# A change to a kernel

A Trainium2 kernel in raw Bass. Each change is traced through the code before it is run; then its result is given, and at the end why.

## The inputs

From the reference program:

~~~python
kernel_name = 'mk_conv_preact_d2_conv_nhwc384_r2_5b3025'
~~~

The reference program's inputs, by name, type and shape:

~~~text
x: float32 [16, 56, 56, 192]
L0_conv_A: float32 [192, 192]
L0_conv_Bm: float32 [192, 192]
L0_conv_Cm: float32 [192, 192]
L0_conv_ln1_w: float32 [192]
L0_conv_ln1_b: float32 [192]
L0_conv_ln2_w: float32 [192]
L0_conv_ln2_b: float32 [192]
L0_conv_W1: float32 [192, 768]
L0_conv_b1: float32 [768]
L0_conv_W2: float32 [768, 192]
L0_conv_b2: float32 [192]
L1_conv_qkv_w: float32 [576, 192]
L1_conv_qkv_b: float32 [576]
L1_conv_proj_w: float32 [192, 192]
L1_conv_proj_b: float32 [192]
L1_conv_rpb_table: float32 [169, 12]
~~~

## The kernel

This version passes the check below. Parts that the changes do not touch are left out, as marked.

~~~python
from contextlib import ExitStack
import numpy as np
import concourse.bass as bass
from concourse import mybir
fp32 = mybir.dt.float32
f32r = mybir.dt.float32r
ALU = mybir.AluOpType
ACT = mybir.ActivationFunctionType
AX = mybir.AxisListType
IMGS, SIDE, C = 16, 56, 192
WS = 7
CELLS = SIDE // WS
WINS = CELLS * CELLS
T = WS * WS
SHIFT = 3
GROUPS, CG = 32, C // 32
HID = 4 * C
# ... lines 18 to 25 stand in the diff
NTOK = TPC * P
FT = HID // P
STEPS = T * CHUNKS
GN_EPS = LN_EPS = 1e-5
UNITS = CELLS * IMGS
SLOT = 64
UP = CELLS // 2
# ... lines 33 to 35 left out
def upto(engine, semaphore, count):
    if isinstance(count, int) and count <= 0:
        return
    engine.wait_ge(semaphore, count)
def build(nc, x, A, Bm, Cm, ln1, ln2, W1, b1, W2, b2,
          qkvT, qkv_b, projT, proj_b, rpb, block_mean, identity, head_masks, onehot, shift_mask, out):
    top = ExitStack()
    def sem(name):
# ... lines 44 to 50 stand in the diff
        blockm = keep("blockm", [P, P])
        neg_half = keep("neg_half", [P, 256])
        acc_x = keep("acc_x", [P, NT, C])
        acc_x2 = keep("acc_x2", [P, NT, C])
        class Split:
            def __init__(self, ctx, name, cols):
                self.parts = [ctx.enter_context(nc.sbuf_tensor(f"{name}_{k}", [P, cols], f32r))
                              for k in ("a_hi", "a_lo", "b_hi", "b_lo")]
            def terms(self, data_hi, data_lo, cols, pick=lambda t: t):
                a_hi, a_lo, b_hi, b_lo = (w[:, cols] for w in self.parts)
                da, db, dl = pick(data_hi[:, 0, :]), pick(data_hi[:, 1, :]), pick(data_lo[:, :])
                return (a_hi, da), (a_hi, dl), (a_lo, da), (b_hi, db), (b_lo, db)
        with ExitStack() as ctx:
            def sb(name, shape, dt=fp32, where=ctx):
                return where.enter_context(nc.sbuf_tensor(name, shape, dt))
            def ps(name, shape, where=ctx):
                return where.enter_context(nc.psum_tensor(name, shape, fp32))
            R1 = sb("R1", [P, NT, C])
            M1 = sb("M1", [P, NT, C])
            W_B, W_A, W_C = (Split(ctx, name, C) for name in ("wB", "wA", "wC"))
# ... lines 71 to 77 left out
            with ExitStack() as pre:
# ... lines 79 to 100 left out
                def _(sp):
                    for k in range(NT):
                        if k >= 2:
                            sp.wait_ge(s_bn, k - 1)
                        sp.dma_start(xs[k % 2][:, :, :], x[k]).then_inc(s_xs[k % 2], 16)
                @block.scalar
                def _(act):
                    for dst, src in ((ident[:, :], identity), (blockm[:, :], block_mean),
# ... lines 109 to 111 left out
                        act.dma_start(dst, src).then_inc(s_w, 16)
                    for raw, src in ((raw_B, Bm), (raw_A, A), (raw_C, Cm), (raw_1, W1)):
                        act.dma_start(raw[:, :, :], src.rearrange("(k p) n -> p k n", p=P)).then_inc(s_w, 16)
# ... lines 115 to 134 left out
                def _(dve):
                    fold = [0]
                    def link(ins):
                        fold[0] += 1
                        ins.then_inc(s_fold, 1)
                        dve.wait_ge(s_fold, fold[0])
# ... lines 141 to 150 left out
                    dve.wait_ge(s_bn, NT)
# ... lines 152 to 166 left out
                    dve.scalar_tensor_tensor(out=gvar[:, :], in0=ps_h[:, 256:512], scalar=0.5,
                                             in1=gshift[:, :], op0=ALU.mult, op1=ALU.subtract).then_inc(s_tab, 1)
# ... lines 169 to 177 left out
                def _(pe):
                    pe.wait_ge(s_w, 16 * WEIGHT_LOADS)
                    rows = (P, CB)
# ... lines 181 to 194 left out
            xn = [sb(f"xn{b}", [P, TPC, C]) for b in range(2)]
# ... lines 196 to 223 left out
            s_t1, s_xh, s_xl = sem("xn_transposed"), sem("xn_hi_ready"), sem("xn_lo_ready")
# ... lines 225 to 246 left out
            def _(sp):
                def slot(t, c):
# ... lines 249 to 254 left out
                    if there(n - 1):
# ... lines 256 to 258 left out
                        sp.wait_ge(s_init, 1)
                        sp.wait_ge(s_x1, n)
                        for q in range(2):
# ... lines 262 to 277 left out
                            for src, dst in parts:
                                sp.dma_start(dst, src).then_inc(s_st[d], 16)
                slots(sp, slot)
                for d in range(2):
                    sp.wait_ge(s_st[d], STORES * T)
            @block.scalar
            def _(act):
# ... lines 285 to 288 left out
                def slot(t, c):
                    n = CHUNKS * t + c
                    if there(n + 1):
# ... lines 292 to 294 left out
                        for k, rows in enumerate((P, CB)):
                            last = act.activation(h_hi[d][0:rows, k, :], ps_h[0:rows, k, :], ACT.Identity,
                                                  bias=hbias[0:rows, k:k + 1])
                        last.then_inc(s_hh, 1)
                    if there(n):
                        for f in range(FT):
# ... lines 301 to 303 left out
                            act.activation(gT[:, f, :], ps_g[:, f % 2, :], ACT.Gelu,
                                           bias=b1f[:, f:f + 1]).then_inc(s_gelu, 1)
                    if there(n + 2):
                        act.wait_ge(s_t1, n + 3)
                        upto(act, s_scan, n + 1)
                        upper_parts(xn_hi[c], ps_h).then_inc(s_xh, 1)
# ... lines 310 to 314 left out
            def _(pool):
# ... lines 316 to 319 left out
                def slot(t, c):
# ... lines 321 to 324 left out
                    if there(n + 1):
# ... lines 326 to 328 left out
                        pool.tensor_tensor(res[d][:, :, :], xt[d][:, :, :],
                                           b2b[:, :].unsqueeze(1).to_broadcast([P, TPC, C]),
                                           ALU.add).then_inc(s_res, 1)
                        pool.wait_ge(s_ve2, n + 2)
                        pool.tensor_tensor(rsb[:, :], veb[:, :], neg_half[:, 0:TPC], ALU.pow).then_inc(s_rs2, 1)
                    if there(n - 1):
# ... lines 335 to 338 left out
                        pool.tensor_tensor(x1sq[:, :, :], x1[d][:, :, :], x1[d][:, :, :], ALU.mult).then_inc(s_sq, 1)
                        a = acc_x[:, TPC * d:TPC * (d + 1), :]
                        pool.tensor_tensor(a, a, x1[d][:, :, :], ALU.add).then_inc(s_acc1, 1)
                        pool.wait_ge(s_sq, n)
                        a = acc_x2[:, TPC * d:TPC * (d + 1), :]
                        pool.tensor_tensor(a, a, x1sq[:, :, :], ALU.add).then_inc(s_acc2, 1)
                slots(pool, slot)
            @block.vector
            def _(dve):
                def lower_parts(hi, lo, full, bias=None):
                    for k, rows, dst in ((0, P, lo[:, :]), (1, CB, hi[CB:P, 1, :])):
                        src, up = full[0:rows, k, :], hi[0:rows, k, :]
# ... lines 351 to 356 left out
                def slot(t, c):
# ... lines 358 to 361 left out
                    if there(n - 1):
# ... lines 363 to 367 left out
                        dve.tensor_tensor(two(x1[d]), tok(ps_o), two(res[d]), ALU.add).then_inc(s_x1, 1)
                    if there(n + 2):
# ... lines 370 to 372 left out
                        dve.tensor_tensor(xn[c][:, :, :], xt[c][:, :, :], R1[:, r, :], ALU.mult).then_inc(s_gs, 1)
                        dve.wait_ge(s_gs, n + 3)
                        dve.tensor_tensor(xn[c][:, :, :], xn[c][:, :, :], M1[:, r, :],
                                          ALU.subtract).then_inc(s_gn, 1)
# ... lines 377 to 386 left out
                        dve.tensor_scalar(vea[:, :], mva[:, :, 1], LN_EPS, None, ALU.add).then_inc(s_ve1, 1)
# ... lines 388 to 392 left out
                    if there(n + 1):
# ... lines 394 to 404 left out
                        dve.tensor_scalar(veb[:, :], mvb[:, :, 1], LN_EPS, None, ALU.add).then_inc(s_ve2, 1)
                        dve.wait_ge(s_res, n + 2)
                        dve.tensor_tensor(two(res[d]), tok(ps_r), two(res[d]), ALU.add).then_inc(s_rsum, 1)
# ... lines 408 to 413 left out
                    if there(n + 2):
                        dve.wait_ge(s_xh, n + 3)
                        lower_parts(xn_hi[c], xn_lo[c], ps_h).then_inc(s_xl, 1)
# ... lines 417 to 421 left out
            def _(pe):
# ... lines 423 to 429 left out
                def slot(t, c):
                    n = CHUNKS * t + c
                    if there(n + 1):
                        d = 1 - c
                        pe.wait_ge(s_xl, n + 2)
                        upto(pe, s_hl, n)
                        for m, rows in enumerate((P, CB)):
                            cols = slice(P * m, P * m + rows)
                            terms = (*W_B.terms(xn_hi[d], xn_lo[d], cols), *W_A.terms(h_hi[d], h_lo[d], cols))
# ... lines 439 to 441 left out
                    if there(n):
                        pe.wait_ge(s_yl, n + 1)
                        for f in range(FT):
                            if f >= 2:
                                pe.wait_ge(s_gelu, FT * n + f - 1)
                            terms = W_1.terms(y_hi, y_lo, slice(P * f, P * (f + 1)))
# ... lines 448 to 450 left out
                    if there(n + 1):
# ... lines 452 to 455 left out
                        for k in range(TPC):
                            terms = W_C.terms(h_hi[d], h_lo[d], slice(0, C), lambda v: v[:, P * k:P * (k + 1)])
# ... lines 458 to 460 left out
                    if there(n + 2):
                        pe.wait_ge(s_xn, n + 3)
                        upto(pe, s_hl, n + 2)
                        transposes(ps_h, xn[c]).then_inc(s_t1, 1)
# ... lines 465 to 472 left out
                    if there(n + 1):
                        pe.wait_ge(s_y, n + 2)
                        upto(pe, s_gelu, FT * n + FT)
                        transposes(ps_g, yb).then_inc(s_t2, 1)
# ... lines 477 to 482 stand in the diff
            def ps(name, shape):
                return ctx.enter_context(nc.psum_tensor(name, shape, fp32))
            NG = NT * GROUPS
            RPB = (2 * WS - 1) ** 2
            hot0, hot1 = sb("hot0", [P, T, P]), sb("hot1", [RPB - P, T, P])
            tab0, tab1 = sb("tab0", [P, HEADS]), sb("tab1", [RPB - P, HEADS])
            mask = sb("mask", [P, 4, T])
# ... lines 490 to 498 stand in the diff
            s_v2, s_p2, s_m2, s_s2 = sem("gn2_steps"), sem("gn2_rstd"), sem("gn2_sums"), sem("gn2_stored")
            s_b2 = sem("bias_gathered")
            block = ctx.enter_context(nc.Block())
            @block.sync
            def _(sp):
# ... lines 504 to 513 stand in the diff
                pool.tensor_tensor(rstd2[:, :], var2[:, :], neg_half[:, :], ALU.pow).then_inc(s_p2, 1)
            @block.tensor
            def _(pe):
                pe.wait_ge(s_v2, 1)
                pe.matmul(ps_m[:, :], blockm[:, :], pm2[:, :, :].rearrange("p a g -> p (a g)"),
                          start=True, stop=True).then_inc(s_m2, 1)
                pe.wait_ge(s_l, 16 * 5)
                for m in range(T):
                    dst = ps_b[:, m // MB, (m % MB) * HEADS:(m % MB + 1) * HEADS]
# ... lines 523 to 535 stand in the diff
                def link(ins):
                    done[0] += 1
                    ins.then_inc(s_v2, 1)
                    dve.wait_ge(s_v2, done[0])
                for k, acc in enumerate((acc_x, acc_x2)):
# ... lines 541 to 543 left out
                dve.wait_ge(s_m2, 1)
# ... lines 545 to 551 left out
                link(dve.tensor_tensor(shift2[:, :], mean2[:, :], rstd2[:, :], ALU.mult))
                link(dve.tensor_scalar(shift2[:, :], shift2[:, :], -1.0, None, ALU.mult))
                for tab, src in ((scale_ch, rstd2), (shift_ch, shift2)):
# ... lines 555 to 562 stand in the diff
                        for b in range(2):
                            m0, m1 = MB * b, min(MB * (b + 1), T)
                            src = ps_b[:, b, 0:(m1 - m0) * HEADS].rearrange("p (m h) -> p h m", h=HEADS)
                            msk = mask[:, 2 * r + k, m0:m1].unsqueeze(1).to_broadcast([P, HEADS, m1 - m0])
# ... lines 567 to 592 stand in the diff
            mx = [sb(f"mx{b}", [P, HEADS]) for b in range(UP)]
# ... lines 594 to 610 stand in the diff
            s_pt, s_ptc = sem("probs_transposed"), sem("probs_copied")
            s_pv, s_o = sem("values_summed"), sem("heads_ready")
            s_pj, s_yo = sem("projected"), sem("unit_out_ready")
            s_rs = sem("unit_residual")
            s_so = [sem(f"unit_stored{b}") for b in range(2)]
            LOADS = 2 + 1
# ... lines 617 to 623 stand in the diff
                    slot(i, 1, 0)
                with engine.Fori(last_row // 2, UNITS // 2 - 1) as i:
# ... lines 626 to 629 left out
            def is_unit(u):
                return not isinstance(u, int) or 0 <= u < UNITS
            def lagged(u, c, p):
# ... lines 633 to 659 stand in the diff
                        sp.wait_ge(s_yo, 2 * u)
                        for w in range(2):
# ... lines 662 to 668 stand in the diff
            @block.gpsimd
# ... lines 670 to 680 stand in the diff
                    e = E[p][:, :, 0:T]
                    pool.tensor_tensor(e, e, ri[p][:, :].unsqueeze(2).to_broadcast([P, HEADS, T]), ALU.mult)\
                        .then_inc(s_nm, 1)
                def slot(i, c, r):
                    u = 2 * i + c
                    for p in range(UP):
# ... lines 687 to 689 left out
                        if is_unit(u) and p == 0:
                            pool.wait_ge(s_xb[c], 16 * LOADS * (i + 1))
                            upto(pool, s_yo, 2 * (u - 1))
# ... lines 693 to 730 stand in the diff
                    for p in range(UP):
                        lu, lc, lp = lagged(u, c, p)
                        k = UP * u + p - 2
                        if is_unit(lu):
# ... lines 735 to 756 stand in the diff
                            act.wait_ge(s_sub, k + 1)
# ... lines 758 to 778 stand in the diff
                    if half == 0:
# ... lines 780 to 786 stand in the diff
                                src)
                    last.then_inc(s_vx, 1)
                def finish(i, c, half):
                    v, d = 2 * i + c - 1, 1 - c
                    dve.wait_ge(s_pj, 2 * v + half + 1)
                    if half == 0:
# ... lines 793 to 799 stand in the diff
                    nxt = is_unit(u + 1)
                    for p in range(UP):
                        pu, pp = (u, p - 1) if p else (u - 1, UP - 1)
                        if is_unit(pu):
                            k = UP * u + p - 1
                            dve.wait_ge(s_ex, k + 1)
                            dve.tensor_reduce(sm[pp][:, :], E[pp][:, :, 0:T], AX.X, ALU.add).then_inc(s_sm, 1)
                            dve.wait_ge(s_sm, k + 1)
# ... lines 808 to 813 stand in the diff
                            tab = bias_tab[r][p // (UP - 1)][:, :, :].rearrange("p (a h) m -> p a (h m)", a=2)
                            dve.scalar_tensor_tensor(out=L[p][:, :, :].rearrange("p (a h) m -> p a (h m)", a=2),
                                                     in0=ps_s[:, :, 0:HEADS // 2 * T], scalar=HD ** -0.5,
                                                     in1=tab, op0=ALU.mult, op1=ALU.add).then_inc(s_lg, 1)
# ... lines 818 to 820 left out
                            dve.tensor_tensor(L[p][:, :, :], L[p][:, :, :],
                                              mx[p][:, :].unsqueeze(2).to_broadcast([P, HEADS, T]),
                                              ALU.subtract).then_inc(s_sub, 1)
                        if nxt and p == 2:
                            spread(i, c, 0)
                        if is_unit(u - 1) and p in (0, 3):
                            finish(i, c, p // 3)
# ... lines 828 to 877 stand in the diff
                        pe.wait_ge(s_vx, 2 * UNITS)
                        pe.wait_ge(s_yo, 2 * (v - 1) + half + 1)
# ... lines 880 to 886 stand in the diff
                def slot(i, c, r):
                    u = 2 * i + c
                    v = u + 1
                    nxt = is_unit(v)
                    for p in range(UP):
                        lu, lc, lp = lagged(u, c, p)
                        if is_unit(lu):
                            k = UP * u + p - 2
# ... lines 895 to 901 stand in the diff
                        if nxt:
# ... lines 903 to 949 stand in the diff
def by_window(a):
    a = np.asarray(a).reshape(NT, 2, CELLS, WS, CELLS, WS, C)
    return np.ascontiguousarray(a.transpose(0, 1, 2, 4, 3, 5, 6).reshape(NT, P, T, C))
def by_column(*vectors, rows):
    return np.ascontiguousarray(np.stack([np.asarray(v).reshape(-1, rows).T for v in vectors], 2))
def from_units(a):
    tok = np.array(cell_tokens())
    row = (WS * (np.arange(CELLS)[:, None] + tok[:, 0]) + tok[:, 2]) % SIDE
    col = (WS * (np.arange(CELLS)[:, None] + tok[:, 1]) + tok[:, 3]) % SIDE
    a = np.asarray(a).reshape(CELLS, IMGS, CELLS, T, C)
    y = np.empty((IMGS, SIDE, SIDE, C), a.dtype)
    y[np.arange(IMGS)[None, :, None, None], row[:, None, None, :], col[None, None, :, :]] = a
    return y
def shape_constants():
# ... lines 964 to 971 stand in the diff
    rel = (yi[:, None] - yi[None, :] + WS - 1) * (2 * WS - 1) + xi[:, None] - xi[None, :] + WS - 1
    onehot = np.zeros(((2 * WS - 1) ** 2, T, P), f)
    for w in range(2):
        onehot[rel.T, np.arange(T)[:, None], SLOT * w + np.arange(T)[None, :]] = 1
# ... lines 976 to 987 left out
def kernel(**inputs):
# ... lines 989 to 992 left out
    arrays = {"x": by_window(inputs["x"])}
    twice = np.r_[0:C, P:C]
    for name in ("W2", "b2"):
        arrays[name] = plain("L0_conv_" + name)
    for name in ("A", "Bm", "Cm", "W1"):
        arrays[name] = np.ascontiguousarray(np.asarray(inputs["L0_conv_" + name])[twice])
# ... lines 999 to 1006 stand in the diff
    arrays.update(shape_constants())
    nc = bacc.Bacc("TRN2", target_bir_lowering=False, num_devices=1)
    args = {n: nc.dram_tensor("in_" + n, a.shape, fp32, kind="ExternalInput").ap() for n, a in arrays.items()}
    out = nc.dram_tensor("out", (UNITS, UP, 2, T, C), fp32, kind="ExternalOutput").ap()
# ... lines 1011 to 1013 left out
~~~

## The check

Each version is built for the chip and then run in the instruction-level simulator with its race detector on. The run must end, and the outputs must be finite and agree with the reference within bounds. A version can fail by a data race, a semaphore race, a deadlock, NaN or inf, wrong values, a read of memory that it has not written, or a refusal by the build. The simulator fills memory that was never written with NaN and refuses most reads of bytes that still belong to an earlier tile.

## Change 1, to the kernel above

~~~diff
--- before.py
+++ after.py
@@ -18,8 +18,7 @@
 HEADS, HD = 12, 16
 P = 128
 CB = C - P
-HALF = C // 2
-PAIRS = HALF // (2 * HD)
+JP = HEADS // 2
 NT = IMGS // 2
 TPC = 4
 CHUNKS = NT // TPC
@@ -44,7 +43,7 @@
         return top.enter_context(nc.semaphore(name))
     with top:
         x1_cells = nc.dram_tensor("x1_cells", [CROW, IMGS, CROW, T, C], fp32).ap()
-        gn2_cols = nc.dram_tensor("gn2_cols", [CELLS, IMGS, HALF, 4], fp32).ap()
+        gn2_rows = nc.dram_tensor("gn2_rows", [IMGS, 2, C], fp32).ap()
         def keep(name, shape):
             return top.enter_context(nc.sbuf_tensor(name, shape, fp32))
         ident = keep("ident", [P, P])
@@ -477,6 +476,7 @@
                 slots(pe, slot)
         bias_tab = [[top.enter_context(nc.sbuf_tensor(f"bias_{r}{k}", [P, HEADS, T], fp32)) for k in range(2)]
                     for r in range(2)]
+        gn_rows = top.enter_context(nc.sbuf_tensor("gn_rows", [P, IMGS, 2 * C], fp32))
         with ExitStack() as ctx:
             def sb(name, shape):
                 return ctx.enter_context(nc.sbuf_tensor(name, shape, fp32))
@@ -490,9 +490,7 @@
             pm2 = sb("pm2", [P, 2, NG])
             mean2, var2, rstd2, shift2 = (sb(f"{w}2", [P, NG]) for w in ("mean", "var", "rstd", "shift"))
             scale_ch, shift_ch = sb("scale_ch", [P, NT, C]), sb("shift_ch", [P, NT, C])
-            gcol = sb("gcol", [HALF, IMGS, 4])
             ps_m = ps("ps_m", [P, 512])
-            ps_c = ps("ps_c", [P, IMGS, 2, 2])
             ps_b = ps("ps_b", [P, 2, 512])
             MB = 512 // HEADS
             s_l = sem("tables_loaded")
@@ -504,10 +502,14 @@
                 for dst, src in ((hot0[:, :, :], onehot[0:P]), (hot1[:, :, :], onehot[P:RPB]),
                                  (tab0[:, :], rpb[0:P]), (tab1[:, :], rpb[P:RPB]), (mask[:, :, :], shift_mask)):
                     sp.dma_start(dst, src).then_inc(s_l, 16)
-                sp.wait_ge(s_v2, 9)
-                for r in range(CELLS):
-                    sp.dma_start(gn2_cols[r].rearrange("i p s -> p i s"), gcol[:, :, :]).then_inc(s_s2, 16)
-                sp.wait_ge(s_s2, 16 * CELLS)
+                sp.wait_ge(s_v2, 8)
+                for q in range(2):
+                    for a, tab in enumerate((scale_ch, shift_ch)):
+                        sp.dma_start(gn2_rows[q:IMGS:2, a, :].unsqueeze(0), tab[WINS * q:WINS * q + 1, :, :]).then_inc(s_s2, 16)
+                sp.wait_ge(s_s2, 16 * 4)
+                sp.dma_start(gn_rows[:, :, :].rearrange("p i c -> p (i c)"),
+                             gn2_rows.rearrange("i a c -> (i a c)").partition_broadcast(P)).then_inc(s_s2, 16)
+                sp.wait_ge(s_s2, 16 * 5)
             @block.gpsimd
             def _(pool):
                 pool.wait_ge(s_v2, 5)
@@ -523,13 +525,6 @@
                     pe.matmul(dst, hot0[:, m, :], tab0[:, :], start=True, stop=False)
                     last = pe.matmul(dst, hot1[:, m, :], tab1[:, :], start=False, stop=True)
                 last.then_inc(s_b2, 1)
-                pe.wait_ge(s_v2, 8)
-                for k in range(NT):
-                    for a, tab in enumerate((scale_ch, shift_ch)):
-                        for h in range(2):
-                            last = pe.matmul(ps_c[0:HALF, 2 * k:2 * k + 2, a, h], tab[:, k, HALF * h:HALF * (h + 1)],
-                                             ident[:, 0:WINS + 1:WINS], start=True, stop=True)
-                last.then_inc(s_m2, 1)
             @block.vector
             def _(dve):
                 done = [0]
@@ -555,8 +550,6 @@
                     last = dve.tensor_copy(tab[:, :, :].rearrange("p k (g e) -> p (k g) e", e=CG),
                                            src[:, :].unsqueeze(2).to_broadcast([P, NG, CG]))
                 link(last)
-                dve.wait_ge(s_m2, 2)
-                link(dve.tensor_copy(gcol[:, :, :], ps_c[0:HALF].rearrange("p i a h -> p i (a h)")))
                 dve.wait_ge(s_b2, 1)
                 for r in range(2):
                     for k in range(2):
@@ -567,26 +560,30 @@
                             last = dve.tensor_tensor(bias_tab[r][k][:, :, m0:m1], src, msk, ALU.add)
                 link(last)
         with ExitStack() as ctx:
-            def sb(name, shape):
-                return ctx.enter_context(nc.sbuf_tensor(name, shape, fp32))
+            def sb(name, shape, dt=fp32):
+                return ctx.enter_context(nc.sbuf_tensor(name, shape, dt))
             def ps(name, shape):
                 return ctx.enter_context(nc.psum_tensor(name, shape, fp32))
             UW = UP * P
             NW = 2 * UP
-            JP = 2 * PAIRS
-            wqkv = sb("wqkv", [HALF, 2, 3 * C])
-            wp = sb("wp", [HALF, 2, C])
-            bqkv = sb("bqkv", [HALF, 3, 2])
-            hm = sb("hm", [HALF, 5])
-            bqm, bkm = sb("bqm", [HALF, 2, PAIRS]), sb("bkm", [HALF, 2, 2])
+            TE = T + T % 2
+            PA = P // (2 * HD)
+            JB = JP // 2
+            W_QKV = Split(ctx, "wqkv", 3 * C)
+            raw = sb("raw_qkv", [P, 2, 3 * C])
+            wp = sb("wp", [P, 2, C])
+            bqkv = sb("bqkv", [P, 5])
+            hm = sb("hm", [P, 2])
+            bkm = sb("bkm", [P, 2, 2])
             pbb = sb("pbb", [P, C])
             xb = [sb(f"xb{b}", [P, UP, C]) for b in range(2)]
-            gnc = [sb(f"gnc{b}", [HALF, 2, 2]) for b in range(2)]
+            gnr = [sb(f"gnr{b}", [P, 2 * C]) for b in range(2)]
+            xn = sb("xn_u", [P, UP, C])
             rs = [sb(f"rs{b}", [P, UP, C]) for b in range(2)]
             yo = [sb(f"yo{b}", [P, UP, C]) for b in range(2)]
-            xT = sb("xT", [HALF, 2, UW])
-            Qm = [sb(f"Qm{b}", [HALF, 2, PAIRS, NW, SLOT]) for b in range(2)]
-            Kp = [sb(f"Kp{b}", [HALF, 2, 2, NW, T]) for b in range(2)]
+            x_hi, x_lo = sb("x_hi", [P, 2, UW], f32r), sb("x_lo", [P, UW], f32r)
+            Qm = [sb(f"Qm{b}", [P, JP, NW, SLOT]) for b in range(2)]
+            Kp = [sb(f"Kp{b}", [P, 2, 2, NW, T]) for b in range(2)]
             Vx = [sb(f"Vx{b}", [P, NW, JP, 2 * HD]) for b in range(2)]
             L = [sb(f"L{b}", [P, HEADS, T]) for b in range(UP)]
             E = [sb(f"E{b}", [P, HEADS, SLOT]) for b in range(UP)]
@@ -594,17 +591,21 @@
             sm = [sb(f"sm{b}", [P, HEADS]) for b in range(UP)]
             ri = [sb(f"ri{b}", [P, HEADS]) for b in range(UP)]
             PT = [sb(f"PT{b}", [P, JP, P]) for b in range(2)]
-            oT = [[sb(f"oT{b}{p}", [HALF, 2, 2, SLOT]) for p in range(UP)] for b in range(2)]
+            oT = [[sb(f"oT{b}{p}", [P, 2, 2, SLOT]) for p in range(UP)] for b in range(2)]
             ps_s = ps("ps_s", [P, 2, 512])
             ps_t = ps("ps_t", [P, 2, 512])
             ps_v = [ps(f"ps_v{b}", [P, 512]) for b in range(2)]
-            ps_w = [ps(f"ps_w{b}", [P, 512]) for b in range(2)]
+            TURN, OUT0, QK, VAL, OUT1 = 0, 2, 3, 6, 8
+            banks = [ps(f"ps_w{b}", [P, 512]) for b in range(2)]
+            def ps_w(task, c):
+                return banks[(task + c) % 2]
             s_w3, s_i3 = sem("attention_weights_loaded"), sem("attention_init")
             s_pad = sem("attention_pads_set")
             s_xb = [sem(f"unit_loaded{b}") for b in range(2)]
-            s_tx, s_xT = sem("unit_transposed"), sem("unit_normed")
-            s_q, s_qm = sem("q_summed"), sem("q_masked")
-            s_k, s_kp = sem("k_summed"), sem("k_masked")
+            s_ns, s_nx = sem("unit_scaled"), sem("unit_normed")
+            s_tx, s_xh, s_xl = sem("unit_transposed"), sem("unit_upper_parts"), sem("unit_lower_parts")
+            s_ws3 = sem("attention_weights_upper_parts")
+            s_qk, s_qkm = sem("queries_keys_summed"), sem("queries_keys_masked")
             s_v, s_vx = sem("v_summed"), sem("v_spread")
             s_sc, s_lg, s_mx, s_sub = sem("scores_summed"), sem("logits"), sem("row_maxima"), sem("maxima_off")
             s_ex, s_sm, s_ri, s_nm = sem("exponentials"), sem("row_sums"), sem("row_reciprocals"), sem("probabilities")
@@ -617,7 +618,7 @@
             block = ctx.enter_context(nc.Block())
             def units(engine, slot):
                 last_row = IMGS * (CELLS - 1)
-                for u in range(-1, 4):
+                for u in range(-2, 4):
                     slot(u // 2, u % 2, 0)
                 with engine.Fori(2, last_row // 2) as i:
                     slot(i, 0, 0)
@@ -633,27 +634,25 @@
                 return (u, c, p - 2) if p >= 2 else (u - 1, 1 - c, p + 2)
             @block.sync
             def _(sp):
-                for dst, src in ((wqkv[:, :, :], qkvT.rearrange("(h p) n -> p h n", h=2)),
-                                 (wp[:, :, :], projT.rearrange("(h p) n -> p h n", h=2)),
-                                 (bqkv[:, :, :], qkv_b),
+                for dst, src in ((raw[:, :, :], qkvT.rearrange("(k p) n -> p k n", p=P)),
+                                 (wp[:, 0, :], projT[0:P]), (wp[0:CB, 1, :], projT[P:C]),
+                                 (bqkv[:, :], qkv_b),
                                  (hm[:, :], head_masks), (pbb[:, :], proj_b.partition_broadcast(P))):
                     sp.dma_start(dst, src).then_inc(s_w3, 16)
                 sp.wait_ge(s_pad, 1)
                 x1_rows = x1_cells.rearrange("r k w t c -> (r k) w t c")
-                cols = gn2_cols.rearrange("r k p s -> (r k) p s")
                 def load(i, c):
                     u = 2 * i + c
                     for w in range(2):
                         src = x1_rows[bass.ds(u + IMGS, 1), w + 1:w + 2 * UP:2, :, :].rearrange("u w t c -> (u t) w c")
                         sp.dma_start(xb[c][SLOT * w:SLOT * w + T, :, :], src).then_inc(s_xb[c], 16)
-                    sp.dma_start(gnc[c][:, :, :].rearrange("p s h -> p (s h)"),
-                                 cols[bass.ds(u, 1), :, :].rearrange("u p s -> (u p) s"))\
+                    sp.dma_start(gnr[c][:, :], gn_rows[:, bass.ds(u % IMGS, 1), :].rearrange("p u c -> p (u c)"))\
                       .then_inc(s_xb[c], 16)
                 def slot(i, c, r):
                     u = 2 * i + c
                     if is_unit(u + 2):
                         upto(sp, s_rs, u + 1)
-                        upto(sp, s_xT, 2 * u + 2)
+                        upto(sp, s_nx, u + 1)
                         load(i + 1, c)
                     if is_unit(u - 1):
                         d = 1 - c
@@ -662,7 +661,6 @@
                             src = yo[d][SLOT * w:SLOT * w + T, :, :]
                             sp.dma_start(out[bass.ds(u - 1, 1), :, w, :, :].rearrange("u p t c -> (u t) p c"), src)\
                               .then_inc(s_so[d], 16)
-                load(0, 0)
                 units(sp, slot)
                 for d in range(2):
                     sp.wait_ge(s_so[d], 32 * UNITS // 2)
@@ -670,11 +668,17 @@
             def _(pool):
                 for b in range(2):
                     pool.memset(xb[b][:, :, :], 0.0)
-                    pool.memset(Qm[b][:, :, :, :, :], 0.0)
+                    pool.memset(Qm[b][:, :, :, :], 0.0)
+                    pool.memset(Kp[b][:, :, :, :, :], 0.0)
                     for p in range(UP):
                         pool.memset(oT[b][p][:, :, :, :], 0.0)
                 pool.memset(rs[0][:, :, :], 0.0).then_inc(s_pad, 1)
-                pool.wait_ge(s_w3, 16 * 5)
+                pool.wait_ge(s_w3, 16 * 6)
+                pool.wait_ge(s_ws3, 1)
+                for t in range(2):
+                    last = pool.tensor_tensor(W_QKV.parts[2 * t + 1][:, :], raw[:, t, :], W_QKV.parts[2 * t][:, :],
+                                              ALU.subtract)
+                last.then_inc(s_pad, 1)
                 def norm(u, p):
                     k = UP * u + p
                     pool.wait_ge(s_ri, k + 1)
@@ -693,38 +697,51 @@
                             pool.tensor_tensor(rs[c][:, :, :], xb[c][:, :, :],
                                                pbb[:, :].unsqueeze(1).to_broadcast([P, UP, C]), ALU.add)\
                                 .then_inc(s_rs, 1)
+                        if is_unit(u + 2) and p >= 2:
+                            if p == 2:
+                                pool.wait_ge(s_xb[c], 16 * LOADS * (i + 2))
+                                upto(pool, s_tx, 2 * (u + 2))
+                                pool.tensor_tensor(xn[:, :, :], xb[c][:, :, :],
+                                                   gnr[c][:, 0:C].unsqueeze(1).to_broadcast([P, UP, C]), ALU.mult)\
+                                    .then_inc(s_ns, 1)
+                            else:
+                                pool.wait_ge(s_ns, u + 3)
+                                pool.tensor_tensor(xn[:, :, :], xn[:, :, :],
+                                                   gnr[c][:, C:2 * C].unsqueeze(1).to_broadcast([P, UP, C]), ALU.add)\
+                                    .then_inc(s_nx, 1)
                 units(pool, slot)
             @block.scalar
             def _(act):
-                act.wait_ge(s_w3, 16 * 5)
+                act.wait_ge(s_w3, 16 * 6)
+                for t in range(2):
+                    last = act.activation(W_QKV.parts[2 * t][:, :], raw[:, t, :], ACT.Copy)
+                last.then_inc(s_ws3, 1)
                 act.wait_ge(s_i3, 2)
                 act.wait_ge(s_pad, 1)
-                def normed(i, c, h):
-                    v, d = 2 * i + c + 1, 1 - c
+                def upper(i, c, h):
+                    v, rows = 2 * i + c + 1, (P, CB)[h]
                     act.wait_ge(s_tx, 2 * v + h + 1)
                     if h == 0:
                         upto(act, s_v, 2 * v)
-                    act.activation(xT[:, h, :], ps_w[h][0:HALF, :], ACT.Identity,
-                                   scale=gnc[d][:, 0, h:h + 1], bias=gnc[d][:, 1, h:h + 1]).then_inc(s_xT, 1)
-                def query(i, c, h):
+                    act.activation(x_hi[0:rows, h, :], ps_w(TURN + h, c)[0:rows, :], ACT.Copy).then_inc(s_xh, 1)
+                def masked(i, c, m):
                     v, d = 2 * i + c + 1, 1 - c
-                    act.wait_ge(s_q, 2 * v + h + 1)
-                    if h == 0:
+                    full = ps_w(QK + m, c)[:, 0:NW * TE].rearrange("p (w t) -> p w t", t=TE)[:, :, 0:T]
+                    act.wait_ge(s_qk, 3 * v + m + 1)
+                    if m == 0:
                         upto(act, s_sc, UP * (v - 1))
-                    for j in range(PAIRS):
-                        last = act.activation(Qm[d][:, h, j, :, 0:T],
-                                              ps_w[1 - h][0:HALF, 0:NW * T].rearrange("p (w t) -> p w t", t=T),
-                                              ACT.Identity, scale=hm[:, j:j + 1], bias=bqm[:, h, j:j + 1])
-                    last.then_inc(s_qm, 1)
-                def key(i, c, h):
-                    v, d = 2 * i + c + 1, 1 - c
-                    act.wait_ge(s_k, 2 * v + h + 1)
-                    for e in range(2):
-                        last = act.activation(Kp[d][:, h, e, :, :],
-                                              ps_w[1 - h][0:HALF, 0:NW * T].rearrange("p (w t) -> p w t", t=T),
-                                              ACT.Identity, scale=hm[:, PAIRS + e:PAIRS + e + 1],
-                                              bias=bkm[:, h, e:e + 1])
-                    last.then_inc(s_kp, 1)
+                    queries = {0: range(PA), 1: range(PA, JP), 2: ()}[m]
+                    for j in queries:
+                        src = 2 * HD * j if m == 0 else CB + 2 * HD * (j - PA)
+                        dst = 2 * HD * (j % PA)
+                        last = act.activation(Qm[d][dst:dst + 2 * HD, j, :, 0:T], full[src:src + 2 * HD],
+                                              ACT.Identity, bias=bqkv[src:src + 2 * HD, m:m + 1])
+                    if m > 0:
+                        rows, k = (CB, 1) if m == 1 else (P, 0)
+                        for e in range(2):
+                            last = act.activation(Kp[d][0:rows, k, e, :, :], full[0:rows], ACT.Identity,
+                                                  scale=hm[0:rows, e:e + 1], bias=bkm[0:rows, e, k:k + 1])
+                    last.then_inc(s_qkm, 1)
                 def slot(i, c, r):
                     u = 2 * i + c
                     nxt = is_unit(u + 1)
@@ -735,22 +752,21 @@
                             act.wait_ge(s_pt, k + 1)
                             upto(act, s_pv, k - 1)
                             act.activation(PT[lp % 2][:, :, :].rearrange("p (a b) q -> p a (b q)", a=2),
-                                           ps_t[:, :, 0:PAIRS * P], ACT.Copy).then_inc(s_ptc, 1)
+                                           ps_t[:, :, 0:JB * P], ACT.Copy).then_inc(s_ptc, 1)
                         if nxt and p == 0:
-                            normed(i, c, 0)
-                            normed(i, c, 1)
+                            upper(i, c, 0)
+                            upper(i, c, 1)
                         if nxt and p == 1:
-                            query(i, c, 0)
-                            query(i, c, 1)
+                            masked(i, c, 0)
                         if nxt and p == 2:
-                            key(i, c, 1)
+                            masked(i, c, 2)
                         if is_unit(lu):
                             act.wait_ge(s_pv, k + 1)
                             upto(act, s_pj, 2 * (lu - 1))
-                            for h in range(2):
-                                src = ps_v[lp % 2][0:HALF, h * P:(h + 1) * P].rearrange("p (w t) -> p w t", w=2)
-                                last = act.activation(oT[lc][lp][:, h, :, 0:T], src[:, :, 0:T], ACT.Identity,
-                                                      bias=bqkv[:, 2, h:h + 1])
+                            for h, rows in enumerate((P, CB)):
+                                src = ps_v[lp % 2][0:rows, h * P:(h + 1) * P].rearrange("p (w t) -> p w t", w=2)
+                                last = act.activation(oT[lc][lp][0:rows, h, :, 0:T], src[:, :, 0:T], ACT.Identity,
+                                                      bias=bqkv[0:rows, 3 + h:4 + h])
                             last.then_inc(s_o, 1)
                         if is_unit(u):
                             k = UP * u + p
@@ -758,21 +774,27 @@
                             upto(act, s_pt, k - 3)
                             act.activation(E[p][:, :, 0:T], L[p][:, :, :], ACT.Exp).then_inc(s_ex, 1)
                         if nxt and p == 1:
-                            key(i, c, 0)
+                            masked(i, c, 1)
                 units(act, slot)
             @block.vector
             def _(dve):
+                dve.memset(wp[CB:P, 1, :], 0.0)
                 for b in range(2):
                     dve.memset(Vx[b][:, :, :, :], 0.0)
                 for p in range(UP):
                     last = dve.memset(E[p][:, :, :], 0.0)
                 last.then_inc(s_i3, 1)
-                dve.wait_ge(s_w3, 16 * 5)
-                for h in range(2):
-                    dve.tensor_scalar(bqm[:, h, :], hm[:, 0:PAIRS], bqkv[:, 0, h:h + 1], None, ALU.mult)
-                    last = dve.tensor_scalar(bkm[:, h, :], hm[:, PAIRS:PAIRS + 2], bqkv[:, 1, h:h + 1], None, ALU.mult)
+                dve.wait_ge(s_w3, 16 * 6)
+                for k, column in ((0, 2), (1, 1)):
+                    last = dve.tensor_scalar(bkm[:, :, k], hm[:, :], bqkv[:, column:column + 1], None, ALU.mult)
                 last.then_inc(s_i3, 1)
                 dve.wait_ge(s_i3, 2)
+                def lower(i, c, h):
+                    v, rows = 2 * i + c + 1, (P, CB)[h]
+                    dve.wait_ge(s_xh, 2 * v + h + 1)
+                    dst = x_lo[:, :] if h == 0 else x_hi[CB:P, 1, :]
+                    dve.tensor_tensor(dst, ps_w(TURN + h, c)[0:rows, :], x_hi[0:rows, h, :],
+                                      ALU.subtract).then_inc(s_xl, 1)
                 def spread(i, c, half):
                     v, d = 2 * i + c + 1, 1 - c
                     dve.wait_ge(s_v, 2 * v + half + 1)
@@ -780,7 +802,7 @@
                         upto(dve, s_pv, UP * (v - 1))
                     for w in range(2):
                         for e in range(2):
-                            src = ps_w[1 - half][SLOT * w:SLOT * (w + 1), 0:2 * C]\
+                            src = ps_w(VAL + half, c)[SLOT * w:SLOT * (w + 1), 0:2 * C]\
                                 .rearrange("p (a j e) -> p a j e", a=2, j=JP)[:, :, :, HD * e:HD * (e + 1)]
                             last = dve.tensor_copy(
                                 Vx[d][SLOT * e:SLOT * (e + 1), 4 * half + w:4 * half + w + 3:2, :, HD * e:HD * (e + 1)],
@@ -793,7 +815,7 @@
                         dve.wait_ge(s_rs, v + 1)
                         upto(dve, s_so[d], 32 * (i if c else i - 1))
                     ab = slice(2 * half, 2 * half + 2)
-                    dve.tensor_tensor(yo[d][:, ab, :], ps_w[half][:, 0:2 * C].rearrange("p (a c) -> p a c", a=2),
+                    dve.tensor_tensor(yo[d][:, ab, :], ps_w(OUT1 if half else OUT0, c)[:, 0:2 * C].rearrange("p (a c) -> p a c", a=2),
                                       rs[d][:, ab, :], ALU.add).then_inc(s_yo, 1)
                 def slot(i, c, r):
                     u = 2 * i + c
@@ -808,6 +830,9 @@
                             dve.reciprocal(ri[pp][:, :], sm[pp][:, :]).then_inc(s_ri, 1)
                         if nxt and p == 3:
                             spread(i, c, 1)
+                        if nxt and p == 0:
+                            lower(i, c, 0)
+                            lower(i, c, 1)
                         if is_unit(u):
                             k = UP * u + p
                             dve.wait_ge(s_sc, k + 1)
@@ -828,50 +853,49 @@
                 units(dve, slot)
             @block.tensor
             def _(pe):
-                pe.wait_ge(s_w3, 16 * 5)
+                pe.wait_ge(s_w3, 16 * 6)
                 pe.wait_ge(s_i3, 2)
-                pe.wait_ge(s_pad, 1)
+                pe.wait_ge(s_pad, 2)
                 def turn(i, c, h):
-                    v, d = 2 * i + c + 1, 1 - c
+                    v, rows = 2 * i + c + 1, (P, CB)[h]
                     if h == 0:
-                        pe.wait_ge(s_xb[d], 16 * LOADS * (i + 1 if c == 0 else i + 2))
+                        pe.wait_ge(s_nx, v + 1)
                         upto(pe, s_vx, 2 * v)
-                    else:
                         upto(pe, s_yo, 2 * (v - 2))
                     for p in range(UP):
-                        last = pe.transpose(ps_w[h][0:HALF, P * p:P * (p + 1)],
-                                            xb[d][:, p, HALF * h:HALF * (h + 1)], ident[:, :])
+                        last = pe.transpose(ps_w(TURN + h, c)[0:rows, P * p:P * (p + 1)],
+                                            xn[:, p, P * h:P * h + rows], ident[:, :])
                     last.then_inc(s_tx, 1)
-                def project(h, part, done):
-                    for k in range(2):
-                        last = pe.matmul(ps_w[1 - h][0:HALF, 0:NW * T].rearrange("p (w t) -> p w t", t=T),
-                                         wqkv[:, k, C * part + HALF * h:C * part + HALF * (h + 1)],
-                                         xT[:, k, :].rearrange("p (w t) -> p w t", t=SLOT)[:, :, 0:T],
-                                         start=(k == 0), stop=(k == 1))
-                    last.then_inc(done, 1)
-                def query(v, h):
-                    if h == 0:
-                        pe.wait_ge(s_xT, 2 * v + 2)
+                def project(i, c, m):
+                    v = 2 * i + c + 1
+                    if m == 0:
+                        pe.wait_ge(s_xl, 2 * v + 2)
+                    elif m == 1:
+                        upto(pe, s_yo, 2 * (v - 2) + 1)
                     else:
-                        upto(pe, s_yo, 2 * (v - 2) + 1)
-                    project(h, 0, s_q)
-                def key(v, h):
-                    pe.wait_ge(s_qm, 2 * v + h + 1)
-                    project(h, 1, s_k)
-                def values(v, half):
-                    pe.wait_ge(s_kp, 2 * v + half + 1)
+                        pe.wait_ge(s_qkm, 3 * v + 1)
+                    terms = W_QKV.terms(x_hi, x_lo, slice(P * m, P * (m + 1)),
+                                        lambda a: a.rearrange("p (w t) -> p w t", t=SLOT)[:, :, 0:TE])
+                    for k, (w, x) in enumerate(terms):
+                        last = pe.matmul(ps_w(QK + m, c)[:, 0:NW * TE].rearrange("p (w t) -> p w t", t=TE), w, x,
+                                         start=(k == 0), stop=(k == len(terms) - 1))
+                    last.then_inc(s_qk, 1)
+                def values(i, c, half):
+                    v = 2 * i + c + 1
+                    pe.wait_ge(s_qkm, 3 * v + half + 2)
                     for a in range(2):
                         p = 2 * half + a
-                        for k in range(2):
-                            last = pe.matmul(ps_w[1 - half][:, C * a:C * (a + 1)], xT[:, k, P * p:P * (p + 1)],
-                                             wqkv[:, k, 2 * C:3 * C], start=(k == 0), stop=(k == 1))
+                        terms = W_QKV.terms(x_hi, x_lo, slice(2 * C, 3 * C), lambda t: t[:, P * p:P * (p + 1)])
+                        for k, (w, x) in enumerate(terms):
+                            last = pe.matmul(ps_w(VAL + half, c)[:, C * a:C * (a + 1)], x, w,
+                                             start=(k == 0), stop=(k == len(terms) - 1))
                     last.then_inc(s_v, 1)
                 def mix(i, c, half):
                     v, d = 2 * i + c - 1, 1 - c
                     pe.wait_ge(s_o, UP * v + 2 * half + 2)
                     if is_unit(v + 2):
                         if half == 0:
-                            pe.wait_ge(s_xT, 2 * (v + 2) + 1)
+                            pe.wait_ge(s_xl, 2 * (v + 2) + 1)
                         else:
                             pe.wait_ge(s_vx, 2 * (v + 2) + 1)
                     else:
@@ -880,7 +904,7 @@
                     for a in range(2):
                         p = 2 * half + a
                         for k in range(2):
-                            last = pe.matmul(ps_w[half][:, C * a:C * (a + 1)],
+                            last = pe.matmul(ps_w(OUT1 if half else OUT0, c)[:, C * a:C * (a + 1)],
                                              oT[d][p][:, k, :, :].rearrange("p w t -> p (w t)"),
                                              wp[:, k, :], start=(k == 0), stop=(k == 1))
                     last.then_inc(s_pj, 1)
@@ -895,7 +919,7 @@
                             pe.wait_ge(s_nm, k + 1)
                             upto(pe, s_ptc, k)
                             for j in range(JP):
-                                last = pe.transpose(ps_t[:, j // PAIRS, P * (j % PAIRS):P * (j % PAIRS + 1)],
+                                last = pe.transpose(ps_t[:, j // JB, P * (j % JB):P * (j % JB + 1)],
                                                     E[lp][:, 2 * j:2 * j + 2, :].rearrange("p h m -> p (h m)"),
                                                     ident[:, :])
                             last.then_inc(s_pt, 1)
@@ -903,47 +927,42 @@
                             if p == 0:
                                 turn(i, c, 0)
                             if p == 1:
-                                query(v, 0)
+                                project(i, c, 0)
                             if p == 2:
-                                key(v, 1)
+                                project(i, c, 2)
                             if p == 3:
-                                values(v, 1)
+                                values(i, c, 1)
                         if is_unit(u):
                             k = UP * u + p
                             if p == 0:
-                                pe.wait_ge(s_qm, 2 * u + 2)
-                                pe.wait_ge(s_kp, 2 * u + 2)
+                                pe.wait_ge(s_qkm, 3 * u + 3)
                             upto(pe, s_lg, k)
                             for w in range(2):
-                                for h in range(2):
-                                    for j in range(PAIRS):
-                                        last = pe.matmul(ps_s[SLOT * w:SLOT * (w + 1), h, 2 * T * j:2 * T * (j + 1)],
-                                                         Qm[c][:, h, j, 2 * p + w, :],
-                                                         Kp[c][:, h, :, 2 * p + w, :], start=True, stop=True)
+                                for j in range(JP):
+                                    last = pe.matmul(ps_s[SLOT * w:SLOT * (w + 1), j // JB,
+                                                          2 * T * (j % JB):2 * T * (j % JB + 1)],
+                                                     Qm[c][:, j, 2 * p + w, :],
+                                                     Kp[c][:, j // PA, :, 2 * p + w, :], start=True, stop=True)
                             last.then_inc(s_sc, 1)
                         if nxt and p == 0:
                             turn(i, c, 1)
                         if nxt and p == 1:
-                            query(v, 1)
+                            project(i, c, 1)
                         if nxt and p == 2:
-                            values(v, 0)
+                            values(i, c, 0)
                         if is_unit(lu):
                             k = UP * u + p - 2
                             pe.wait_ge(s_ptc, k + 1)
                             pe.wait_ge(s_vx, 2 * lu + 2)
                             upto(pe, s_o, k - 1)
                             for w in range(2):
-                                for h in range(2):
-                                    for j in range(PAIRS):
-                                        last = pe.matmul(
-                                            ps_v[lp % 2][2 * HD * j:2 * HD * (j + 1),
-                                                         P * h + SLOT * w:P * h + SLOT * w + T],
-                                            Vx[lc][:, 2 * lp + w, PAIRS * h + j, :],
-                                            PT[lp % 2][:, PAIRS * h + j, SLOT * w:SLOT * w + T],
-                                            start=True, stop=True)
+                                for j in range(JP):
+                                    row, col = 2 * HD * (j % PA), P * (j // PA) + SLOT * w
+                                    last = pe.matmul(ps_v[lp % 2][row:row + 2 * HD, col:col + T],
+                                                     Vx[lc][:, 2 * lp + w, j, :],
+                                                     PT[lp % 2][:, j, SLOT * w:SLOT * w + T],
+                                                     start=True, stop=True)
                             last.then_inc(s_pv, 1)
-                        if nxt and p == 1:
-                            key(v, 0)
                         if is_unit(u - 1) and p in (0, 3):
                             mix(i, c, p // 3)
                 units(pe, slot)
@@ -964,8 +983,7 @@
     f = np.float32
     part = np.arange(P)
     block_mean = ((part[:, None] // WINS) == (part[None, :] // WINS)).astype(f) / WINS
-    ch = np.arange(HALF)
-    masks = np.stack([(ch // (2 * HD) == j) for j in range(PAIRS)] + [(ch // HD % 2 == e) for e in range(2)], 1)
+    masks = np.stack([part // HD % 2 == e for e in range(2)], 1)
     tok = np.array(cell_tokens())
     yi = WS * tok[:, 0] + tok[:, 2] - SHIFT
     xi = WS * tok[:, 1] + tok[:, 3] - SHIFT
@@ -999,8 +1017,9 @@
     for name in ("ln1", "ln2"):
         arrays[name] = by_column(*(np.asarray(inputs[f"L0_conv_{name}_{k}"])[twice] for k in "wb"), rows=P)
     arrays["b1"] = by_column(inputs["L0_conv_b1"], rows=P)[:, :, 0]
-    arrays["qkvT"] = np.ascontiguousarray(np.asarray(inputs["L1_conv_qkv_w"]).T)
-    arrays["qkv_b"] = by_column(inputs["L1_conv_qkv_b"], rows=HALF)[:, :, 0].reshape(HALF, 3, 2)
+    columns = np.r_[0:P, C + P:2 * C, P:C, C:C + P, 2 * C:3 * C]
+    arrays["qkvT"] = np.ascontiguousarray(np.asarray(inputs["L1_conv_qkv_w"]).T[twice][:, columns])
+    arrays["qkv_b"] = by_column(np.asarray(inputs["L1_conv_qkv_b"])[np.r_[columns, 2 * C + P:3 * C]], rows=P)[:, :, 0]
     arrays["projT"] = np.ascontiguousarray(np.asarray(inputs["L1_conv_proj_w"]).T)
     arrays["proj_b"] = plain("L1_conv_proj_b")
     arrays["rpb"] = plain("L1_conv_rpb_table")
~~~

### Trace

1. Diff, hunk by hunk.
- Constants: `HALF` and `PAIRS` go, `JP = 6`.
- DRAM `gn2_rows` replaces `gn2_cols`; a kept SBUF `gn_rows` [128,16,384] is added.
- Middle block: `gcol`, `ps_c`, the PE matmuls on ident and one DVE link go. SP now does 4 row stores and one broadcast load on `s_s2`.
- Last block, buffers: f32r split `W_QKV`, `raw`, `xn`, `gnr`, `x_hi`, `x_lo`; `Qm`, `Kp`, `wp`, `oT` on 128 partitions; TE=50, PA=4, JB=3.
- PSUM: `ps_w(task, c)` picks `banks[(task+c)%2]`.
- Semaphores: `s_ns`, `s_nx`, `s_xh`, `s_xl`, `s_ws3`, `s_qk`, `s_qkm`. `units` starts at -2.
- SP: six weight loads; `load` takes `gnr` from `gn_rows` at `u % IMGS`.
- Pool: extra memsets, lower weight parts, `xn` in two steps.
- ACT: `upper`, `masked`. DVE: `lower`, `memset(wp[CB:P..])`. PE: `turn`, `project`, `values`, `mix`, scores and PV regrouped.
- Host: columns, masks and biases reordered.

2. Middle block. PE used to wait `s_v2` 8 for both channel tables, and SP now waits for the same 8. Image 2k+q sits at partition 64q of tile k, and `gn2_rows[q:IMGS:2, a, :]` takes [1,8,192] from partition 64q, so the shapes and images match. The four stores give 64 and SP waits `16 * 4` before it reads the DRAM back, then waits 80. The waits that went with the removed PE matmuls (`s_m2` 2, `s_v2` 9 on SP) are gone as well. No wait is stranded.

3. Space in the last block. Printed kept buffers come to about 48 KB with `gn_rows` 24576. The block adds about 133 KB (Qm 24576, Kp 12544, Vx 12288, E 12288, W_QKV 9216, and so on). The total of roughly 181 KB is well under 208 KiB. PSUM: 2+2+2+2 = 8 banks.

4. Weights. DMAs: raw, wp twice, bqkv, hm, pbb = 6, against `16 * 6`. `raw` half 1 holds channels 128..191 twice, which fits `terms`, where db carries hi in rows 0..63 and lo in 64..127. ACT increments `s_ws3` before it waits on `s_pad`; Pool waits `s_ws3` after its first `s_pad` increment, so there is no cycle. PE waits `s_pad` 2. `wp` rows 64..127 of half 1 are set by DVE ahead of `s_i3`; the DMA takes rows 0..63 only.

5. Load and norm. At u=-2, SP loads unit 0; at u=-1, unit 1; at u=0 it waits `s_rs` 1 and `s_nx` 1 and loads unit 2 into `xb[0]`. Pool in slot u waits `16 * LOADS * (i + 2)`: 48 at u=-2. `xn` is one buffer: Pool waits `s_tx` 2(u+2), which is both turns of unit u+1, its last readers. PE waits `s_nx` v+1. The pads of `xb` are zero, so `xn` is finite there. `u % IMGS` on a loop value is taken as a legal expression; the Trainium skill does not say.

6. Split of x. `upper` waits `s_tx` 2v+h+1 and, for h=0, `s_v` 2v, after all `values` of v-1. `lower` waits `s_xh`. Could DVE's `lower(1)`, placed before the logits of p=0, deadlock? It needs turn 1, which follows scores k=4u; those wait `s_lg` 4u, met in the previous slot. No cycle.

7. Layout. Block m=1 has keys 128..191 in rows 0..63 and queries 128..191 in rows 64..127; `src = CB + 32(j-4)` is 64 and 96, dst 0 and 32. Bias columns: 640/128 = 5. `Qm` and the unused `Kp` rows are zeroed before `s_pad` 1. PV: rows 0,32,64,96, a legal set of start partitions; h=1 reads rows 0..63, written by j=4,5. f32r outputs have 8·50 = 400 columns, under 512.

8. Banks, middle trip in slot u, v=u+1. PE order is TURN0(0), TURN1(1), OUT0(2), QK0(3), QK1(4), QK2(5), VAL0(6), VAL1(7), OUT1(8), so banks alternate, also into the next slot. Each task needs the reader of the task two before:
- TURN0: `s_vx` 2v. TURN1: `s_yo` 2(v-2), waited at h=0.
- OUT0: `s_xl` 2v+1. QK0: `s_xl` 2v+2.
- QK1: `s_yo` 2(v-2)+1. QK2: `s_qkm` 3v+1.
- VAL0: 3v+2. VAL1: 3v+3. OUT1: `s_vx` 2v+1.
All agree. First trips lack OUT tasks, but the earlier users of those banks are covered by `s_xl` and `s_vx`.

9. Last trips: what does `mix` wait when `is_unit(v + 2)` is false? The lines are `pe.wait_ge(s_vx, 2 * UNITS)` and `pe.wait_ge(s_yo, 2 * (v - 1) + half + 1)`. The latter waits for the same half of the previous unit, which suited `ps_w[half]`. Now OUT0=2 and OUT1=8 are both even, so both halves of one unit share a bank.

10. Slot 127 (v=126, c=1): both halves use bank 1. `mix` half 1 waits `s_yo` 252; the read of half 0 gives 253. Is it ordered otherwise? At p=3 PE first issues scores k=511, which wait `s_lg` 511, the logits of p=2. DVE issues those after `finish` half 0 at p=0. That orders it.

11. Slot 128 (v=127, c=0): both halves use bank 0. Half 1 waits `s_yo` 2·126+2 = 254, while the DVE read of half 0 gives 255. There are no scores now, as unit 128 does not exist. PE's other waits before half 1: `s_nm` 512, `s_ptc` 512, `s_o` 512. `s_nm` 512 rests on the reciprocals of (127,3), which DVE issues at p=0 before `finish` half 0. `s_o` rests on `s_pv` and on `s_pj` 252. Pool's printed `s_yo` wait is under `is_unit(u)`, false here. Nothing makes PE wait for count 255.

12. So `dve.tensor_tensor(yo[d][:, ab, :], ps_w(OUT1 if half else OUT0, c)...)` reads bank 0 columns 0..383 for half 0, and PE writes the same columns for half 1 with no ordering. The tail lines of `units` are left out, but only slot 128 can finish unit 127, so it must be run.

13. Weighing. Set-up, layout, loads and the steady rotation hold. The fault met is the drain: the stale `s_yo` count in `mix` for the last unit allows a PE write against a DVE read of one PSUM bank. In time the read probably comes first, which would leave the values right, but the race detector looks for order. The forecast is a data race on `ps_w0`.

Verdict before the run: it fails with a data race (chance of passing: 12 in 100).

### Result

The version failed with a data race.

~~~text
PsumBankConflict: PSUM bank conflict (core 0): PE WRITE(ps_w0) and the earlier DVE READ(ps_w0) both use PSUM bank 6, partitions 0-31, and nothing orders them: the earlier instruction is DVE instruction #7926 and engine PE is only synchronized with DVE instructions through #7925.
Prior Instruction I-4954 : DVE TensorTensor wait:S[unit_stored1]>=2016 out=[dt.float32@yo1_set:[[768, 128], [1, 384]]] in=[dt.float32@ps_w0_set:[[512, 128], [1, 384]], dt.float32@rs1_set:[[768, 128], [1, 384]]] op=AluOpType.add  update:S[unit_out_ready]++1
Current Instruction I-7226 :  PE Matmult wait:S[unit_out_ready]>=254 out=[dt.float32@ps_w0_set:[[512, 128], [1, 192]]] in=[dt.float32@wp_set:[[384, 128], [1, 192]], dt.float32@oT12_set:[[256, 128], [1, 128]]] start_tensor_calc=True stop_tensor_calc=False tile_size=(128, 128) tile_position=(0, 0) 
~~~

## Trying a fix

Steps 11 and 12 found it: I-7226 waits for `s_yo` 254, while I-4954, DVE #7926, reads `ps_w0` for half 0 of unit 127 (its 2016 is 32 * 63) and gives 255. The wait in `mix` must follow the shared bank: `2 * v + half`.

~~~diff
--- before.py
+++ after.py
@@ -901,5 +901,5 @@
                     else:
                         pe.wait_ge(s_vx, 2 * UNITS)
-                        pe.wait_ge(s_yo, 2 * (v - 1) + half + 1)
+                        pe.wait_ge(s_yo, 2 * v + half)
                     for a in range(2):
                         p = 2 * half + a
~~~

Half 1 of units 126 and 127 now waits for 253 and 255, the reads of half 0. Half 0 waits for 252 and 254, already given in the slot before. `finish` half 0 needs only `s_pj` from the earlier `mix`, so no cycle appears. No space changes. The fault came in the last slot, so most orderings have been run; wrong values in the regrouped projections are the remaining risk. Chance of passing: 89 in 100.

The patched version passed the check.

The run confirms that the patch cures the race and uncovers no further failure; the patched version was not run on a chip. Half 1 gets the count it needs. Half 0 now waits for 252 and 254 where 251 and 253 sufficed. For `finish` half 0 the forecast names only `s_pj` from the earlier `mix`. It also waits for `dve.wait_ge(s_rs, v + 1)` and `upto(dve, s_so[d], 32 * (i if c else i - 1))`; neither rests on this `mix`, so no cycle follows.

## Why change 1 failed

The deciding rule is on the PSUM page of the Trainium skill: a TensorE write and a VectorE read on one bank and quadrant at once raise `PSUM_COLLISION` and can return wrong data. The unordered pair exposes a chip to that; whether the two would overlap in time was not run. Before the change, `ps_w[half]` gave each half its own bank, so the same half of the previous unit was the reader to wait for.

The trace in hindsight. The forecast before the first run was right, and by the right cause. Step 11 decided it: one bank for both halves, and no other PE wait that covers the read. The message fits its account that the reciprocals of (127,3) are the last DVE work ordered before the `finish` read, since the ordering stops one instruction short of it.

Step 10's ordering of unit 126 through `s_lg` 511 holds; the patched version makes that order explicit with a count of 253.

Step 12 inferred slot 128 from left-out tail lines of `units`; the message settles that it runs. Step 5 took `u % IMGS` as legal without support; the build accepted it.

To carry over. When fixed PSUM banks become a rotation, recompute every wait that guards bank reuse, including the last-trip branches where intervening users and their waits are absent. Compare the awaited count with the count raised by the bank's most recent reader, and where it falls short, look for another wait that already orders that read, as step 10 did for unit 126.
